# A change to a kernel

A Trainium2 kernel in Tile. Each change is traced through the code before it is run; then its result is given, and at the end why.

## The inputs

From the reference program:

~~~python
kernel_name = 'mk_adj_resnorm_d2_adj_512_bfedf4'
def setup_inputs(seed: int = 0):
    np.random.seed(seed)
    _w = jnp.asarray
    def _rec_inputs():
        import jax
        import jax.numpy as jnp
        _gk = jax.random.key(seed)
        x = -0.0003929 + 0.9999 * jax.random.normal(jax.random.fold_in(_gk, 1), (64, 256, 512), jnp.float32)
        _a = jax.random.bernoulli(jax.random.fold_in(_gk, 2), 0.125, (64, 256, 256))
        _a = jnp.logical_or(_a, jnp.swapaxes(_a, -1, -2))
        _a = jnp.logical_or(_a, jnp.eye(256, dtype=bool))
        _af = _a.astype(jnp.float32)
        _af = _af * jax.random.uniform(jax.random.fold_in(_gk, 3), (64, 256, 256), jnp.float32, 0.05, 1)
        adj = _af
        _nm = jnp.ones((64, 256), dtype=bool)
        nodemask = jnp.where(_nm, 1.0, 0.0).astype(jnp.float32)
        return x, adj, nodemask
    x, adj, nodemask = _rec_inputs()
    def _L0_gnn_setup():
        import jax, jax.numpy as jnp
        import numpy as np
        EPS = 1e-06
        key = jax.random.key(seed)
        k1, k2, k3 = jax.random.split(key, 3)
        B, N, F, O = (8, 4096, 512, 512)
        x = jax.random.normal(k1, (B, N, F), dtype=jnp.float32)
        adj = jax.random.uniform(k2, (B, N, N), dtype=jnp.float32)
        W = jax.random.normal(k3, (O, 2 * F), dtype=jnp.float32) * (1.0 / np.sqrt(2 * F))
        return {'x': x, 'adj': adj, 'W': W}
    _L0_gnn_all = _L0_gnn_setup()
    _L0_gnn_in = {k: v for k, v in _L0_gnn_all.items() if k in ('W', )}
    del _L0_gnn_all
    def _L1_gnn_setup():
        import jax, jax.numpy as jnp
        import numpy as np
        B, N, IN_DIM, ATT_DIM = (2, 8192, 512, 512)
        key = jax.random.key(seed)
        k1, k2, k3, k4 = jax.random.split(key, 4)
        X = jax.random.normal(k1, (B, N, IN_DIM), dtype=jnp.float32)
        adj = jax.random.uniform(k2, (B, N, N), dtype=jnp.float32)
        mask = jnp.ones((B, N), dtype=jnp.float32)
        Wqk = jax.random.normal(k3, (IN_DIM, 2 * ATT_DIM), dtype=jnp.float32) / np.sqrt(IN_DIM)
        Wv = jax.random.normal(k4, (IN_DIM, IN_DIM), dtype=jnp.float32) / np.sqrt(IN_DIM)
        return {'X': X, 'adj': adj, 'mask': mask, 'Wqk': Wqk, 'Wv': Wv}
    _L1_gnn_all = _L1_gnn_setup()
    _L1_gnn_in = {k: v for k, v in _L1_gnn_all.items() if k in ('Wqk', 'Wv', )}
    del _L1_gnn_all
    return {
        "x": x,
        "adj": adj,
        "nodemask": nodemask,
        "L0_gnn_W": _L0_gnn_in["W"],
        "L1_gnn_Wqk": _L1_gnn_in["Wqk"],
        "L1_gnn_Wv": _L1_gnn_in["Wv"],
    }
~~~

## The kernel

This version passes the check below.

~~~python
from collections import deque
from contextlib import ExitStack
import concourse.bass as bass
import concourse.tile as tile
from concourse import mybir
from concourse._compat import with_exitstack
from concourse.masks import make_identity
F32 = mybir.dt.float32
BF16 = mybir.dt.bfloat16
AF = mybir.ActivationFunctionType
OP = mybir.AluOpType
AX = mybir.AxisListType
P = 128
Q = 32
DEG_EPS = 1e-6
LN_EPS = 1e-5
A11, A21, A12, A22 = ((u, v) for u in range(2) for v in range(2))
S1, S2, S3, S4 = range(4)
class Side:
    def __init__(self, pool, name):
        self.pool, self.name = pool, name
        self.a = pool.tile([P, 2, 2, 2, 2, P], F32, name=name)
        self.s = self.i = None
    def open_sums(self):
        self.s = self.pool.tile([P, 2, 4, 2, P], F32, name=self.name + "_s")
        self.i = self.pool.tile([P, 4, 3, P], F32, name=self.name + "_i")
    def block(self, s, ks):
        return self.s[:, ks, s] if isinstance(s, int) else self.a[:, ks, s[0], :, s[1]]
    def chunk(self, s, k, e):
        return self.s[:, k, s, e] if isinstance(s, int) else self.a[:, k, s[0], e, s[1]]
    def first_row(self, k, e):
        return self.a[:, k, :, e, 0]
@with_exitstack
def resnorm_kernel(
    ctx: ExitStack,
    tc: tile.TileContext,
    x: bass.AP,
    x_t: bass.AP,
    adj: bass.AP,
    adj_t: bass.AP,
    mask_t: bass.AP,
    w_t: bass.AP,
    wqk_t: bass.AP,
    wv: bass.AP,
    out: bass.AP,
):
    nc = tc.nc
    B, N, F = x.shape
    A = wqk_t.shape[0] // 2
    NT, NF, NA = N // P, F // P, A // P
    H, HF = NF // 2, F // 2
    NP = B // 2
    assert NT == 2 and NF == 4 and B % 2 == 0
    inv_scale = 1.0 / float(A) ** 0.5
    nc.scalar.preload_act_table_set("natural_log_exp_and_others")
    const = ctx.enter_context(tc.tile_pool(name="const", bufs=1))
    pool = ctx.enter_context(tc.tile_pool(name="pool", bufs=1))
    small = ctx.enter_context(tc.tile_pool(name="small", bufs=4))
    psum = ctx.enter_context(tc.tile_pool(name="psum", bufs=1, space=bass.MemoryType.PSUM))
    dram = ctx.enter_context(tc.tile_pool(name="dram", bufs=2, space=bass.MemoryType.DRAM))
    banks = [[psum.tile([P, F], F32, name=f"bank{2 * n + k}") for k in range(2)] for n in range(4)]
    (adjs, rows, xs, Xs, rdegs, sumsA, sumsM, owns, ys, zs, aggs, vs, x1Ts, scores, columns, rows_d, rows_w,
     probs) = ({} for _ in range(18))
    late_work, spare = deque(), [0.0]
    def tick(us):
        spare[0] = min(spare[0] + us, 1.5)
        while late_work and spare[0] > 0.0:
            cost, work = late_work.popleft()
            spare[0] -= cost
            work()
    def flush():
        while late_work:
            late_work.popleft()[1]()
    def soon(us=0.7):
        spare[0] -= us
    def run(order, **units):
        for name in order.split():
            units[name].pop(0)()
    vector, placed = [None], [None]
    def mm(ps, a, b, start=False):
        i = nc.tensor.matmul(ps, a, b, start=start, stop=True, skip_group_check=True)
        tc.keep_in_program_order(i)
    def first(out, in_):
        return tc.keep_in_program_order(nc.sync.dma_start(out, in_))
    dma = [first]
    def load_adj(j):
        adjs[j] = pool.tile([P, 2, NT, N], F32, name="adj", bufs=2)
        for k in range(2):
            dma[0](adjs[j][:, k], adj_t[2 * j + k].rearrange("(t p) i -> p t i", p=P))
    def load_rows(j):
        rows[j] = pool.tile([P, 2 * NT * F], F32, name="turn")[:, :2 * NT * N].rearrange(
            "p (k t n) -> p k t n", k=2, t=NT)
        for k in range(2):
            dma[0](rows[j][:, k], adj[2 * j + k].rearrange("(t p) j -> p t j", p=P))
    def load_x(j):
        xs[j] = pool.tile([P, 2, NT, F], F32, name="x")
        for k in range(2):
            dma[0](xs[j][:, k], x[2 * j + k].rearrange("(t p) f -> p t f", p=P))
    def load_xT(j):
        Xs[j] = Side(pool, "xT")
        for k in range(2):
            dma[0](Xs[j].a[:, k].rearrange("p h e t n -> p (h e) (t n)"),
                   x_t[2 * j + k].rearrange("(c p) n -> p c n", p=P))
    w0 = const.tile([P, 2 * NF, F], F32, name="w0")
    w1 = const.tile([P, 2 * NF, F], F32, name="w1")
    setup = ExitStack()
    sp = setup.enter_context(tc.tile_pool(name="setup", bufs=1))
    wqk = sp.tile([P, 2 * NA, F], F32, name="wqk")
    for a in range(NA):
        src = wqk_t.rearrange("(h a p) f -> a p h f", p=P, h=2)[a]
        first(wqk.rearrange("p (h a) f -> a p h f", h=2)[a], src)
    w0_of = w_t.rearrange("(k h p) o -> k p h o", p=P, h=H)
    for k in (0, 2):
        first(w0[:, k * H:(k + 1) * H, :], w0_of[k])
    load_xT(0)
    for k in (3, 1):
        first(w0[:, k * H:(k + 1) * H, :], w0_of[k])
    load_adj(0)
    load_rows(0)
    load_x(0)
    mask_sb = const.tile([P, B, NT], F32, name="mask_sb")
    first(mask_sb, mask_t)
    first(w1[:, NF:, :], wv.rearrange("(c p) o -> p c o", p=P))
    dma[0] = nc.sync.dma_start
    ident = const.tile([P, P], F32, name="ident")
    make_identity(nc, ident)
    eps = const.tile([P, 1], F32, name="eps")
    nc.vector.memset(eps, LN_EPS)
    wide = [const.tile([P, Q], F32, name=f"wide{k}") for k in (0, 1)]
    for w in wide:
        nc.vector.memset(w, 0.0)
    ones = const.tile([1, P], BF16, name="ones")
    nc.vector.memset(ones, 1.0)
    def fill(pair):
        for k in range(2):
            mm(pair[k].rearrange("p (a n) -> p a n", n=P), ones,
               ones[:, None, :].to_broadcast([1, F // P, P]), start=True)
    for pair in banks:
        fill(pair)
    def weight_product(c, ps):
        def unit(a):
            def go():
                mm(ps, wqk[:, a, c * P:(c + 1) * P], wqk[:, NA + a, :], start=(a == 0))
                if a == NA - 1:
                    nc.scalar.copy(w1[:, c, :], ps)
                tick(0.85)
            return go
        return [unit(a) for a in range(NA)]
    def weight_sums(w, name):
        b11, b21, b12, b22 = (w[:, k * H:(k + 1) * H, :] for k in range(4))
        t1, t2, t4 = (const.tile([P, H, F], F32, name=f"{name}{k}") for k in (1, 2, 4))
        it = const.tile([P, 3, 3, HF], F32, name=f"{name}i")
        sides = {"B22": b22, "T2": t2, "T3": b12, "T4": t4}
        nc.vector.tensor_sub(t1, b12, b11)
        nc.vector.tensor_sub(t2, b22, t1)
        nc.vector.tensor_sub(b12, b22, b12)
        nc.vector.tensor_sub(t4, b21, t2)
        both = w[:, :NF, :].rearrange("p (h e) f -> p h e f", h=2)
        for b, k in ((both, slice(0, 2)), (t1[:, None], slice(2, 3))):
            c11, c12, c21, c22 = (b[:, :, e, h * HF:(h + 1) * HF] for e in range(2) for h in range(2))
            i1, i2, i4 = (it[:, r, k] for r in range(3))
            nc.vector.tensor_sub(i1, c12, c11)
            nc.vector.tensor_sub(i2, c22, i1)
            nc.vector.tensor_sub(c12, c22, c12)
            nc.vector.tensor_sub(i4, c21, i2)
        for n, (p, b) in enumerate((("P1", b11), ("P2", b21), ("P5", t1))):
            sides[p] = {"B11": b[:, 0, :HF], "B21": b[:, 1, :HF], "B22": b[:, 1, HF:], "T3": b[:, 0, HF:],
                        "T1": it[:, 0, n], "T2": it[:, 1, n], "T4": it[:, 2, n]}
        return sides
    def outer_sums(X, eng, ks=slice(0, 2)):
        if X.s is None:
            X.open_sums()
        a = lambda s: X.block(s, ks)
        eng.tensor_add(a(S1), a(A21), a(A22))
        eng.tensor_sub(a(S2), a(S1), a(A11))
        eng.tensor_sub(a(S3), a(A11), a(A21))
        eng.tensor_sub(a(S4), a(A12), a(S2))
    def inner_sums(X, eng):
        for ks, b in ((slice(0, 2), X.first_row), (slice(2, 3), lambda k, e: X.s[:, k, S1:S1 + 1, e])):
            a11, a12, a21, a22 = (b(k, e) for k in range(2) for e in range(2))
            i = [X.i[:, r, ks] for r in range(4)]
            eng.tensor_add(i[0], a21, a22)
            eng.tensor_sub(i[1], i[0], a11)
            eng.tensor_sub(i[2], a11, a21)
            eng.tensor_sub(i[3], a12, i[1])
    def adj_sums(j):
        a, s = adjs[j], pool.tile([P, 4, 2, P], F32, name="sa", bufs=2)
        a11, a21, a12, a22 = (a[:, :, t, h * P:(h + 1) * P] for t in range(2) for h in range(2))
        nc.gpsimd.tensor_add(s[:, 0], a21, a22)
        nc.gpsimd.tensor_sub(s[:, 1], s[:, 0], a11)
        nc.gpsimd.tensor_sub(s[:, 2], a11, a21)
        nc.gpsimd.tensor_sub(s[:, 3], a12, s[:, 1])
        return {"A11": a11, "A12": a12, "A22": a22, "S1": s[:, 0], "S2": s[:, 1], "S3": s[:, 2], "S4": s[:, 3]}
    def mask_adj(j):
        for k in range(2):
            for t in range(NT):
                nc.scalar.activation(adjs[j][:, k, t], adjs[j][:, k, t], AF.Copy,
                                     scale=mask_sb[:, 2 * j + k, t:t + 1])
    def degrees(j):
        deg = small.tile([P, 2, NT], F32, name="deg")
        r = rows.pop(j)
        for k in range(2):
            for t in range(NT):
                nc.scalar.activation(r[:, k, t], r[:, k, t], AF.Copy, accum_out=deg[:, k, t:t + 1])
        rdegs[j] = small.tile([P, 2, NT], F32, name="rdeg")
        nc.vector.tensor_scalar(rdegs[j], deg, DEG_EPS, None, op0=OP.max)
        nc.vector.reciprocal(rdegs[j], rdegs[j])
    def inner(p, X, sides, w, q, done=lambda fifth: None):
        n, block = {"P1": (0, A11), "P2": (1, A12), "P5": (2, S1)}[p]
        b = sides[p]
        s = lambda r: X.i[:, r, n]
        lo, hi = w[:, :HF], w[:, HF:]
        fifth = small.tile([P, HF], F32, name="fifth", bufs=2)
        def first_two():
            mm(hi, s(0), b["T1"], start=True)
            mm(lo, X.chunk(block, 0, 0), b["B11"])
            nc.scalar.copy(q[0][:, :HF], lo)
            tick(0.85)
        def second():
            mm(lo, s(1), b["T2"])
            nc.scalar.copy(q[0][:, HF:], lo)
            tick(0.43)
        def third():
            mm(lo, s(2), b["T3"])
            nc.scalar.copy(q[1].rearrange("p (h f) -> p h f", h=2),
                           lo[:, None, :].to_broadcast([P, 2, HF]))
            nc.scalar.copy(fifth, hi)
            mm(q[0][:, :HF], X.chunk(block, 0, 1), b["B21"])
            tick(0.85)
        def last_two():
            mm(q[1][:, :HF], X.chunk(block, 1, 1), b["T4"])
            mm(q[0][:, HF:], s(3), b["B22"])
            if p != "P2":
                for k in range(2):
                    nc.vector.tensor_add(q[k][:, HF:], q[k][:, HF:], fifth)
                soon(0.8)
            done(fifth)
            tick(0.85)
        return [first_two, second, third, last_two]
    def add_fifth(to, fifth):
        return nc.vector.tensor_add(to, to, fifth[:, None, :].to_broadcast([P, 2, HF])).ins
    def outer(ps, k, X, slot, b, done=None):
        def unit(e):
            def go():
                mm(ps[k], X.chunk(slot, k, e), b[:, e])
                if e == H - 1 and done:
                    done(k)
                tick(0.85)
            return go
        return [unit(e) for e in range(H)]
    def sums_T(val):
        b11, b12, b21, b22 = (val[:, :, t, h * HF:(h + 1) * HF] for t in range(NT) for h in range(2))
        tv = pool.tile([P, 4, 2, HF], F32, name="tv")
        t1, t2, t3, t4 = (tv[:, r] for r in range(4))
        nc.vector.tensor_sub(t1, b12, b11)
        nc.vector.tensor_sub(t2, b22, t1)
        nc.vector.tensor_sub(t3, b22, b12)
        nc.vector.tensor_sub(t4, b21, t2)
        soon(4.0)
        return {"B11": b11, "B21": b21, "B22": b22, "T1": t1, "T2": t2, "T3": t3, "T4": t4}
    def gather(a, w, dst, u, p5, p2):
        r11, r12, r21, r22 = (dst[:, :, t, h * HF:(h + 1) * HF] for t in range(NT) for h in range(2))
        def twice(ps, s, b, start=True):
            for k in range(2):
                mm(ps[:, k * HF:(k + 1) * HF], a[s][:, k], w[b][:, k], start=start and k == 0)
        def of(ps):
            return ps.rearrange("p (k f) -> p k f", k=2)
        def u1():
            twice(u, "A11", "B11")
            nc.scalar.copy(r11, of(u))
            tick(0.85)
        def g2():
            twice(p2, "A12", "B21")
            nc.vector.tensor_add(r11, of(p2), r11)
            soon()
            tick(0.85)
        def g5():
            twice(p5, "S1", "T1")
            tick(0.85)
        def u2():
            twice(u, "S2", "T2", start=False)
            nc.scalar.copy(r12, of(u))
            tick(0.85)
        def u3():
            twice(u, "S3", "T3", start=False)
            nc.scalar.copy(r22, of(u))
            nc.vector.tensor_add(r22, of(p5), r22)
            soon()
            tick(0.85)
        def g3():
            twice(p5, "S4", "B22", start=False)
            nc.vector.tensor_add(r12, of(p5), r12)
            soon()
            tick(0.85)
        def u4():
            twice(u, "A22", "T4", start=False)
            nc.scalar.copy(r21, of(u))
            tick(0.85)
        return dict(a=[u1], b=[g2], c=[g5], d=[u2], e=[u3], f=[g3], g=[u4])
    def layer_norm(src, mv, n):
        def stats(t):
            st = small.tile([P, 6], F32, name="st")
            nc.vector.bn_stats(st, src[:, t])
            nc.vector.bn_aggr(mv[:, t], st)
        def scale():
            rstd = small.tile([P, n], F32, name="rstd")
            nc.scalar.activation(rstd, mv[:, :, 1], AF.Ln, bias=eps)
            nc.scalar.activation(rstd, rstd, AF.Exp, scale=-0.5)
            shift = small.tile([P, n], F32, name="shift")
            nc.vector.scalar_tensor_tensor(shift, mv[:, :, 0], -1.0, rstd, op0=OP.mult, op1=OP.mult)
            for t in range(n):
                nc.scalar.activation(src[:, t], src[:, t], AF.Identity, bias=shift[:, t:t + 1],
                                     scale=rstd[:, t:t + 1])
        return [(0.8, lambda t=t: stats(t)) for t in range(n)], [(0.2, scale)]
    def norm0(j):
        own, z, rdeg = owns[j], zs.pop(j), rdegs.pop(j)
        x1Ts[j] = Side(pool, "x1T")
        work = []
        def combine(k, t):
            o = own[:, k, t]
            nc.vector.scalar_tensor_tensor(o, z[:, k, t], rdeg[:, k, t:t + 1], o, op0=OP.mult, op1=OP.add)
            nc.vector.scalar_tensor_tensor(o, o, 0.0, xs[j][:, k, t], op0=OP.max, op1=OP.add)
        for k in range(2):
            mv = small.tile([P, NT, 2], F32, name="mv")
            stats, scale = layer_norm(own[:, k], mv, NT)
            for t in range(NT):
                work += [(1.5, lambda k=k, t=t: combine(k, t)), stats[t]]
            work += scale
        if j < NP - 1:
            work.append((0.0, lambda: late_work.extendleft(reversed(transpose_rows(j)))))
        late_work.extend(work)
    def transpose_rows(j):
        sq = pool.tile([P, 2 * NT * F], F32, name="turn").rearrange(
            "p (b k c t q) -> p b k c t q", b=P // Q, k=2, c=NF, t=NT)
        to = x1Ts[j].a.rearrange("f k h e t (a q) -> f (k h e t) a q", q=Q)
        def turn(k, t):
            nc.vector.transpose(sq[:, :, k, :, t].rearrange("p b c q -> p c b q"), owns[j][:, k, t])
        def place():
            for a in range(P // Q):
                for b in range(P // Q):
                    placed[0] = nc.sync.dma_start(
                        to[b * Q:(b + 1) * Q, :, a],
                        sq[a * Q:(a + 1) * Q, b].rearrange("p k c t q -> p (k c t) q")).ins
        return [(0.7, lambda k=k, t=t: turn(k, t)) for k in range(2) for t in range(NT)] + [(0.0, place)]
    def scale_scores(j, to):
        nc.vector.scalar_tensor_tensor(to, scores.pop(j), inv_scale, mask_sb[:, 2 * j:2 * j + 2, :],
                                       op0=OP.mult, op1=OP.mult)
    def send_scores(j):
        w = columns[j] = wide[j % 2]
        scale_scores(j, w[:, :2 * NT].rearrange("p (k t) -> p k t", k=2))
        turned = small.tile([P, Q], F32, name="turned", bufs=2)
        nc.vector.transpose(turned, w)
        soon(0.4)
        d = dram.tile([2 * NT, P], F32, name="d")
        for a in range(P // Q):
            nc.sync.dma_start(d[:, a * Q:(a + 1) * Q], turned[a * Q:a * Q + 2 * NT, :])
        rows_d[j] = d
    def fetch_scores(j):
        row, d = small.tile([P, 2, N], F32, name="row", bufs=1), rows_d.pop(j)
        rows_w[j] = row
        with tc.issue_after(placed[0]):
            nc.sync.dma_start(row, d.rearrange("(k t) p -> k (t p)", k=2).partition_broadcast(P))
    def softmax(j):
        w, row = columns.pop(j), rows_w.pop(j)
        top = small.tile([P, 2], F32, name="top")
        nc.vector.reduce_max(top, row, axis=AX.X, negate=True)
        total = small.tile([P, 2], F32, name="total")
        p = probs[j] = small.tile([P, 2, NT], F32, name="probs", bufs=2)
        for k in range(2):
            nc.scalar.activation(row[:, k], row[:, k], AF.Exp, bias=top[:, k:k + 1],
                                 accum_out=total[:, k:k + 1])
            nc.scalar.activation(p[:, k], w[:, k * NT:(k + 1) * NT], AF.Exp, bias=top[:, k:k + 1])
        nc.vector.reciprocal(total, total)
        nc.vector.tensor_tensor(p, p, total[:, :, None].to_broadcast([P, 2, NT]), op=OP.mult)
    def finish(j):
        v, x1 = vs[j], owns.pop(j)
        work = []
        def add(k, t):
            nc.vector.scalar_tensor_tensor(v[k][:, t], v[k][:, t], probs[j][:, k, t:t + 1], x1[:, k, t],
                                           op0=OP.mult, op1=OP.add)
        def store(k):
            nc.sync.dma_start(out[2 * j + k].rearrange("(t p) f -> p t f", p=P), v[k])
        for k in range(2):
            mv = small.tile([P, NT, 2], F32, name="mv")
            stats, scale = layer_norm(v[k], mv, NT)
            for t in range(NT):
                work += [(0.7, lambda k=k, t=t: add(k, t)), stats[t]]
            work += scale + [(0.0, lambda k=k: store(k))]
        late_work.extend(work)
    def turn_last(X, x1, k, ps):
        for t in range(NT):
            for c in range(NF):
                tc.keep_in_program_order(
                    nc.tensor.transpose(ps[t][:, c * P:(c + 1) * P], x1[:, k, t, c * P:(c + 1) * P], ident))
            copy = nc.scalar.copy if t else nc.vector.tensor_copy
            copy(X.a[:, k, :, :, t].rearrange("p h e m -> p (h e) m"), ps[t].rearrange("p (c m) -> p c m", c=NF))
    def softmax_last(j, k, w, ps):
        wr = ps[0][:1, :N]
        for t in range(NT):
            tc.keep_in_program_order(nc.tensor.transpose(wr[:, t * P:(t + 1) * P], w[:, k, t:t + 1], ident))
        top = small.tile([1, 1], F32, name="top1", bufs=2)
        nc.vector.reduce_max(top, wr, axis=AX.X, negate=True)
        e = small.tile([P, HF], F32, name="fifth", bufs=2)[:1]
        total = small.tile([1, 1], F32, name="total1", bufs=2)
        nc.scalar.activation(e, wr, AF.Exp, bias=top, accum_out=total)
        nc.vector.reciprocal(total, total)
        nc.vector.tensor_scalar(e, e, total, None, op0=OP.mult)
        for t in range(NT):
            tc.keep_in_program_order(
                nc.tensor.transpose(ps[1][:, t:t + 1], e[:, t * P:(t + 1) * P], ident[:1, :1]))
        nc.vector.tensor_copy(probs[j][:, k], ps[1][:, :NT])
    def layer0(j, o, u, y):
        own, yt = owns[j], ys[j]
        def after_p1(fifth):
            for k in range(2):
                nc.scalar.copy(own[:, k, 0], u[k])
        def after_p2(fifth):
            for k in range(2):
                nc.vector.tensor_add(own[:, k, 0], o[k], own[:, k, 0])
            vector[0] = add_fifth(own[:, :, 0, HF:], fifth)
            soon(2.1)
        def after_p6(k):
            nc.scalar.copy(yt[:, k, 0], u[k])
        def after_p7(k):
            nc.scalar.copy(yt[:, k, 1], u[k])
            add = nc.vector.tensor_add(yt[:, k, 1], y[k], yt[:, k, 1])
            if k == 1:
                tc.keep_in_program_order(add)
            vector[0] = add.ins
            soon()
        def after_p4(k):
            nc.scalar.copy(own[:, k, 1], u[k])
        def after_p3(k):
            nc.vector.tensor_add(yt[:, k, 0], y[k], yt[:, k, 0])
            soon()
        return after_p1, after_p2, after_p3, after_p4, None, after_p6, after_p7
    def layer1(j, q, o, u, y):
        v, agg = vs[j], aggs[j]
        sc = scores[j] = small.tile([P, 2, NT], F32, name="scores", bufs=3)
        def dot(a, k, t):
            nc.vector.scalar_tensor_tensor(a, a, 1.0, agg[:, k, t], op0=OP.mult, op1=OP.mult,
                                           accum_out=sc[:, k, t:t + 1])
            soon()
        def after_p1(fifth):
            for k in range(2):
                nc.scalar.copy(q[:, k], u[k])
        def after_p2(fifth):
            for k in range(2):
                nc.vector.tensor_add(q[:, k], o[k], q[:, k])
            add_fifth(q[:, :, HF:], fifth)
            soon(2.1)
        def after_p6(k):
            nc.scalar.copy(v[k][:, 0], u[k])
        def after_p7(k):
            nc.scalar.copy(v[k][:, 1], u[k])
            nc.vector.tensor_add(v[k][:, 1], y[k], v[k][:, 1])
            soon()
        def after_agg():
            for k in range(2):
                dot(q[:, k], k, 0)
        def after_p4(k):
            dot(u[k], k, 1)
        def after_p3(k):
            nc.vector.tensor_add(v[k][:, 0], y[k], v[k][:, 0])
            soon()
        return after_p1, after_p2, after_p3, after_p4, after_agg, after_p6, after_p7
    def pairs(ps, X, slot, b, done):
        return outer(ps, 0, X, slot, b, done) + outer(ps, 1, X, slot, b, done)
    wp = banks[2]
    run("m m m m n n n n", m=weight_product(0, wp[0]), n=weight_product(1, wp[1]))
    W0 = weight_sums(w0, "t0_")
    outer_sums(Xs[0], nc.vector)
    inner_sums(Xs[0], nc.gpsimd)
    sumsA[0] = adj_sums(0)
    degrees(0)
    W1 = None
    pu, py, pf, pw = banks
    open1 = None
    late = None
    for j in range(NP):
        if j == 1:
            setup.close()
            late = ctx.enter_context(tc.tile_pool(name="late", bufs=1))
            W1 = weight_sums(w1, "t1_")
        X = Xs.pop(j)
        owns[j] = pool.tile([P, 2, NT, F], F32, name="own", bufs=3)
        if j > 0:
            load_adj(j)
            sumsA[j] = adj_sums(j)
        u, y, o = pf, pu, py
        if j == 0:
            rest = weight_product(2, py[0]) + weight_product(3, py[1])
            open1 = rest[:6]
        elif j == 1:
            open1 = [lambda: None] * 6
        ys[j] = pool.tile([P, 2, NT, F], F32, name="y")
        a1, a2, a3, a4, _, a6, a7 = layer0(j, o, u, y)
        run("i f i f f i f i", i=inner("P1", X, W0, pw[0], u, a1), f=open1)
        if j > 1:
            send_scores(j - 2)
        p6, p7 = pairs(u, X, S2, W0["T2"], a6), pairs(u, X, S3, W0["T3"], a7)
        run("i f i f p i p i", i=inner("P5", X, W0, pw[1], y), f=open1, p=p6)
        if j > 0:
            flush()
        if j > 1:
            fetch_scores(j - 2)
        if j > 0:
            with tc.issue_after(placed[0]):
                load_x(j)
        if j == 0:
            run("m m", m=rest[6:])
        run("i f i f f i f i", i=inner("P2", X, W0, pw[0], o, a2), f=p6 + p7[:2])
        if j > 0:
            with tc.issue_after(vector[0]):
                outer_sums(x1Ts[j - 1], nc.vector)
                inner_sums(x1Ts[j - 1], nc.gpsimd)
        p4, p3 = pairs(u, X, A22, W0["T4"], a4), pairs(y, X, S4, W0["B22"], a3)
        run("a a b b", a=p7[2:], b=p4)
        if j > 1:
            with tc.issue_after(vector[0]):
                softmax(j - 2)
            soon(1.5)
            finish(j - 2)
        run("c c c c b b", b=p4, c=p3)
        T = sums_T(ys[j])
        if j + 1 < NP:
            load_xT(j + 1)
            load_rows(j + 1)
        zs[j] = pool.tile([P, 2, NT, F], F32, name="z")
        g = gather(sumsA.pop(j), T, zs[j], pw[1], pw[0], o[0])
        if j == 0:
            run("a b c d e f g", **g)
        else:
            u2, o2, y2 = pf, pu, py
            Y = x1Ts.pop(j - 1)
            vs[j - 1] = [late.tile([P, NT, F], F32, name="v", bufs=2) for _ in range(2)]
            aggs[j - 1] = late.tile([P, 2, NT, F], F32, name="agg")
            b1, b2, b3, b4, b5, b6, b7 = layer1(j - 1, ys[j][:, :, 0], o2, u2, y2)
            p2 = inner("P2", Y, W1, o[0], o2, b2)
            h = pairs(u2, Y, S2, W1["T2"], b6)
            run("i a i b i c i d k e h k h g k h f k h", i=inner("P1", Y, W1, o[1], u2, b1), k=p2, h=h, **g)
        flush()
        norm0(j)
        mask_adj(j)
        sumsM[j] = adj_sums(j)
        if j + 1 < NP:
            outer_sums(Xs[j + 1], nc.gpsimd)
            inner_sums(Xs[j + 1], nc.gpsimd)
            degrees(j + 1)
        if j > 0:
            T = sums_T(owns[j - 1])
            g = gather(sumsM.pop(j - 1), T, aggs[j - 1], pw[0], pu[1], pu[0])
            open1 = pairs(u2, Y, A22, W1["T4"], b4) + pairs(y2, Y, S4, W1["B22"], b3)
            run("i a i b i c i d h h e h h g p f p", p=open1, i=inner("P5", Y, W1, pw[1], y2),
                h=pairs(u2, Y, S3, W1["T3"], b7), **g)
            b5()
            pu, pf = pf, pu
    j = NP - 1
    X = x1Ts[j]
    run("f f f f f f", f=open1)
    send_scores(j - 1)
    fetch_scores(j - 1)
    flush()
    T = sums_T(owns[j])
    for k in range(2):
        turn_last(X, owns[j], k, (pf, pw)[k])
        outer_sums(X, nc.vector, slice(k, k + 1))
    inner_sums(X, nc.gpsimd)
    softmax(j - 1)
    finish(j - 1)
    for pair in (pf, pw):
        fill(pair)
    u, o, y = pf, pu, py
    vs[j] = [late.tile([P, NT, F], F32, name="v", bufs=2) for _ in range(2)]
    aggs[j] = late.tile([P, 2, NT, F], F32, name="agg")
    q = pool.tile([P, 2, NT, F], F32, name="y")[:, :, 0]
    b1, b2, b3, b4, b5, b6, b7 = layer1(j, q, o, u, y)
    g = gather(sumsM.pop(j), T, aggs[j], pw[0], o[1], o[0])
    run("i a i b i c i d e f g", i=inner("P1", X, W1, pw[1], u, b1), **g)
    run("i h i h i h i h", i=inner("P5", X, W1, pw[0], y), h=pairs(u, X, S2, W1["T2"], b6))
    run("i h i h i h i h", i=inner("P2", X, W1, pw[1], o, b2), h=pairs(u, X, S3, W1["T3"], b7))
    b5()
    run("h h h h", h=pairs(u, X, A22, W1["T4"], b4))
    w = small.tile([P, 2, NT], F32, name="w", bufs=1)
    scale_scores(j, w)
    run("h h h h", h=pairs(y, X, S4, W1["B22"], b3))
    probs[j] = small.tile([P, 2, NT], F32, name="probs", bufs=2)
    for k in range(2):
        softmax_last(j, k, w, (pw, pu)[k])
    finish(j)
    flush()
def kernel(x, adj, nodemask, L0_gnn_W, L1_gnn_Wqk, L1_gnn_Wv):
    import numpy as np
    import concourse.bacc as bacc
    from concourse.bass_utils import run_bass_kernel_spmd
    B, N, F = x.shape
    nc = bacc.Bacc("TRN2", target_bir_lowering=False, num_devices=1, dynamic_dma_scratch_size=1024)
    given = {
        "x": np.ascontiguousarray(x),
        "x_t": np.ascontiguousarray(np.transpose(x, (0, 2, 1))),
        "adj": np.ascontiguousarray(adj),
        "adj_t": np.ascontiguousarray(np.transpose(adj, (0, 2, 1))),
        "mask_t": np.ascontiguousarray(np.transpose(np.reshape(nodemask, (B, N // P, P)), (2, 0, 1))),
        "w_t": np.ascontiguousarray(np.transpose(L0_gnn_W)),
        "wqk_t": np.ascontiguousarray(np.transpose(L1_gnn_Wqk)),
        "wv": np.ascontiguousarray(L1_gnn_Wv),
    }
    args = [nc.dram_tensor(n, a.shape, mybir.dt.from_np(a.dtype), kind="ExternalInput").ap()
            for n, a in given.items()]
    args.append(nc.dram_tensor("out", (B, N, F), F32, kind="ExternalOutput").ap())
    with tile.TileContext(nc) as tc:
        resnorm_kernel(tc, *args)
    r = run_bass_kernel_spmd(nc, [given], core_ids=[0])
    return r.results[0]["out"]
~~~

## The check

Each version is built for the chip and then run in the instruction-level simulator with its race detector on. The run must end, and the outputs must be finite and agree with the reference within bounds. A version can fail by a data race, a semaphore race, a deadlock, NaN or inf, wrong values, a read of memory that it has not written, or a refusal by the build. The simulator fills memory that was never written with NaN and refuses most reads of bytes that still belong to an earlier tile. Tile gives a tile its slot at its first write; tiles of one tag take their slots in the order in which the code first writes them, while other ready work may be reordered; a deadlock over slots is found when the kernel is built.

## Change 1, to the kernel above

~~~diff
--- before.py
+++ after.py
@@ -76,30 +76,30 @@
     def run(order, **units):
         for name in order.split():
             units[name].pop(0)()
-    vector, placed = [None], [None]
+    vector = [None]
     def mm(ps, a, b, start=False):
         i = nc.tensor.matmul(ps, a, b, start=start, stop=True, skip_group_check=True)
         tc.keep_in_program_order(i)
     def first(out, in_):
         return tc.keep_in_program_order(nc.sync.dma_start(out, in_))
-    dma = [first]
+    send = first
     def load_adj(j):
         adjs[j] = pool.tile([P, 2, NT, N], F32, name="adj", bufs=2)
         for k in range(2):
-            dma[0](adjs[j][:, k], adj_t[2 * j + k].rearrange("(t p) i -> p t i", p=P))
+            first(adjs[j][:, k], adj_t[2 * j + k].rearrange("(t p) i -> p t i", p=P))
     def load_rows(j):
         rows[j] = pool.tile([P, 2 * NT * F], F32, name="turn")[:, :2 * NT * N].rearrange(
             "p (k t n) -> p k t n", k=2, t=NT)
         for k in range(2):
-            dma[0](rows[j][:, k], adj[2 * j + k].rearrange("(t p) j -> p t j", p=P))
+            first(rows[j][:, k], adj[2 * j + k].rearrange("(t p) j -> p t j", p=P))
     def load_x(j):
         xs[j] = pool.tile([P, 2, NT, F], F32, name="x")
         for k in range(2):
-            dma[0](xs[j][:, k], x[2 * j + k].rearrange("(t p) f -> p t f", p=P))
+            first(xs[j][:, k], x[2 * j + k].rearrange("(t p) f -> p t f", p=P))
     def load_xT(j):
         Xs[j] = Side(pool, "xT")
         for k in range(2):
-            dma[0](Xs[j].a[:, k].rearrange("p h e t n -> p (h e) (t n)"),
+            first(Xs[j].a[:, k].rearrange("p h e t n -> p (h e) (t n)"),
                    x_t[2 * j + k].rearrange("(c p) n -> p c n", p=P))
     w0 = const.tile([P, 2 * NF, F], F32, name="w0")
     w1 = const.tile([P, 2 * NF, F], F32, name="w1")
@@ -121,7 +121,6 @@
     mask_sb = const.tile([P, B, NT], F32, name="mask_sb")
     first(mask_sb, mask_t)
     first(w1[:, NF:, :], wv.rearrange("(c p) o -> p c o", p=P))
-    dma[0] = nc.sync.dma_start
     ident = const.tile([P, P], F32, name="ident")
     make_identity(nc, ident)
     eps = const.tile([P, 1], F32, name="eps")
@@ -210,7 +209,7 @@
         b = sides[p]
         s = lambda r: X.i[:, r, n]
         lo, hi = w[:, :HF], w[:, HF:]
-        fifth = small.tile([P, HF], F32, name="fifth", bufs=2)
+        fifth = []
         def first_two():
             mm(hi, s(0), b["T1"], start=True)
             mm(lo, X.chunk(block, 0, 0), b["B11"])
@@ -224,7 +223,8 @@
             mm(lo, s(2), b["T3"])
             nc.scalar.copy(q[1].rearrange("p (h f) -> p h f", h=2),
                            lo[:, None, :].to_broadcast([P, 2, HF]))
-            nc.scalar.copy(fifth, hi)
+            fifth.append(small.tile([P, HF], F32, name="fifth", bufs=3))
+            nc.scalar.copy(fifth[0], hi)
             mm(q[0][:, :HF], X.chunk(block, 0, 1), b["B21"])
             tick(0.85)
         def last_two():
@@ -232,9 +232,9 @@
             mm(q[0][:, HF:], s(3), b["B22"])
             if p != "P2":
                 for k in range(2):
-                    nc.vector.tensor_add(q[k][:, HF:], q[k][:, HF:], fifth)
+                    nc.vector.tensor_add(q[k][:, HF:], q[k][:, HF:], fifth[0])
                 soon(0.8)
-            done(fifth)
+            done(fifth[0])
             tick(0.85)
         return [first_two, second, third, last_two]
     def add_fifth(to, fifth):
@@ -338,9 +338,13 @@
         def place():
             for a in range(P // Q):
                 for b in range(P // Q):
-                    placed[0] = nc.sync.dma_start(
-                        to[b * Q:(b + 1) * Q, :, a],
-                        sq[a * Q:(a + 1) * Q, b].rearrange("p k c t q -> p (k c t) q")).ins
+                    send(to[b * Q:(b + 1) * Q, :, a],
+                         sq[a * Q:(a + 1) * Q, b].rearrange("p k c t q -> p (k c t) q"))
+                if a == 0 and j > 0:
+                    fetch_scores(j - 1)
+            load_x(j + 1)
+            if j + 2 < NP:
+                load_rows(j + 2)
         return [(0.7, lambda k=k, t=t: turn(k, t)) for k in range(2) for t in range(NT)] + [(0.0, place)]
     def scale_scores(j, to):
         nc.vector.scalar_tensor_tensor(to, scores.pop(j), inv_scale, mask_sb[:, 2 * j:2 * j + 2, :],
@@ -351,23 +355,21 @@
         turned = small.tile([P, Q], F32, name="turned", bufs=2)
         nc.vector.transpose(turned, w)
         soon(0.4)
-        d = dram.tile([2 * NT, P], F32, name="d")
-        for a in range(P // Q):
-            nc.sync.dma_start(d[:, a * Q:(a + 1) * Q], turned[a * Q:a * Q + 2 * NT, :])
-        rows_d[j] = d
+        d = rows_d[j] = dram.tile([P, Q], F32, name="d")
+        send(d, turned)
     def fetch_scores(j):
-        row, d = small.tile([P, 2, N], F32, name="row", bufs=1), rows_d.pop(j)
-        rows_w[j] = row
-        with tc.issue_after(placed[0]):
-            nc.sync.dma_start(row, d.rearrange("(k t) p -> k (t p)", k=2).partition_broadcast(P))
+        row = rows_w[j] = small.tile([P, P // Q, 2 * NT * Q], F32, name="row", bufs=1)
+        d = rows_d.pop(j).rearrange("(a c) q -> a c q", c=Q)[:, :2 * NT, :]
+        send(row, d.rearrange("a c q -> a (c q)").partition_broadcast(P))
     def softmax(j):
         w, row = columns.pop(j), rows_w.pop(j)
         top = small.tile([P, 2], F32, name="top")
-        nc.vector.reduce_max(top, row, axis=AX.X, negate=True)
+        rk = row.rearrange("p a (k c) -> p k a c", k=2)
+        vector[0] = nc.vector.reduce_max(top, rk, axis=AX.XY, negate=True).ins
         total = small.tile([P, 2], F32, name="total")
         p = probs[j] = small.tile([P, 2, NT], F32, name="probs", bufs=2)
         for k in range(2):
-            nc.scalar.activation(row[:, k], row[:, k], AF.Exp, bias=top[:, k:k + 1],
+            nc.scalar.activation(rk[:, k], rk[:, k], AF.Exp, bias=top[:, k:k + 1],
                                  accum_out=total[:, k:k + 1])
             nc.scalar.activation(p[:, k], w[:, k * NT:(k + 1) * NT], AF.Exp, bias=top[:, k:k + 1])
         nc.vector.reciprocal(total, total)
@@ -379,7 +381,7 @@
             nc.vector.scalar_tensor_tensor(v[k][:, t], v[k][:, t], probs[j][:, k, t:t + 1], x1[:, k, t],
                                            op0=OP.mult, op1=OP.add)
         def store(k):
-            nc.sync.dma_start(out[2 * j + k].rearrange("(t p) f -> p t f", p=P), v[k])
+            first(out[2 * j + k].rearrange("(t p) f -> p t f", p=P), v[k])
         for k in range(2):
             mv = small.tile([P, NT, 2], F32, name="mv")
             stats, scale = layer_norm(v[k], mv, NT)
@@ -400,7 +402,7 @@
             tc.keep_in_program_order(nc.tensor.transpose(wr[:, t * P:(t + 1) * P], w[:, k, t:t + 1], ident))
         top = small.tile([1, 1], F32, name="top1", bufs=2)
         nc.vector.reduce_max(top, wr, axis=AX.X, negate=True)
-        e = small.tile([P, HF], F32, name="fifth", bufs=2)[:1]
+        e = small.tile([P, HF], F32, name="fifth", bufs=3)[:1]
         total = small.tile([1, 1], F32, name="total1", bufs=2)
         nc.scalar.activation(e, wr, AF.Exp, bias=top, accum_out=total)
         nc.vector.reciprocal(total, total)
@@ -417,15 +419,13 @@
         def after_p2(fifth):
             for k in range(2):
                 nc.vector.tensor_add(own[:, k, 0], o[k], own[:, k, 0])
-            vector[0] = add_fifth(own[:, :, 0, HF:], fifth)
+            add_fifth(own[:, :, 0, HF:], fifth)
             soon(2.1)
         def after_p6(k):
             nc.scalar.copy(yt[:, k, 0], u[k])
         def after_p7(k):
             nc.scalar.copy(yt[:, k, 1], u[k])
             add = nc.vector.tensor_add(yt[:, k, 1], y[k], yt[:, k, 1])
-            if k == 1:
-                tc.keep_in_program_order(add)
             vector[0] = add.ins
             soon()
         def after_p4(k):
@@ -433,9 +433,11 @@
         def after_p3(k):
             nc.vector.tensor_add(yt[:, k, 0], y[k], yt[:, k, 0])
             soon()
-        return after_p1, after_p2, after_p3, after_p4, None, after_p6, after_p7
+        def after_p5(fifth):
+            pass
+        return after_p1, after_p2, after_p3, after_p4, after_p5, after_p6, after_p7
     def layer1(j, q, o, u, y):
-        v, agg = vs[j], aggs[j]
+        agg = aggs[j]
         sc = scores[j] = small.tile([P, 2, NT], F32, name="scores", bufs=3)
         def dot(a, k, t):
             nc.vector.scalar_tensor_tensor(a, a, 1.0, agg[:, k, t], op0=OP.mult, op1=OP.mult,
@@ -450,20 +452,22 @@
             add_fifth(q[:, :, HF:], fifth)
             soon(2.1)
         def after_p6(k):
-            nc.scalar.copy(v[k][:, 0], u[k])
+            nc.scalar.copy(vs[j][k][:, 0], u[k])
         def after_p7(k):
-            nc.scalar.copy(v[k][:, 1], u[k])
-            nc.vector.tensor_add(v[k][:, 1], y[k], v[k][:, 1])
-            soon()
+            nc.scalar.copy(vs[j][k][:, 1], u[k])
+        def after_p5(fifth):
+            for k in range(2):
+                nc.vector.tensor_add(vs[j][k][:, 1], y[k], vs[j][k][:, 1])
+            soon(1.4)
         def after_agg():
             for k in range(2):
                 dot(q[:, k], k, 0)
         def after_p4(k):
             dot(u[k], k, 1)
         def after_p3(k):
-            nc.vector.tensor_add(v[k][:, 0], y[k], v[k][:, 0])
+            nc.vector.tensor_add(vs[j][k][:, 0], y[k], vs[j][k][:, 0])
             soon()
-        return after_p1, after_p2, after_p3, after_p4, after_agg, after_p6, after_p7
+        return after_p1, after_p2, after_p3, after_p4, after_p5, after_p6, after_p7, after_agg
     def pairs(ps, X, slot, b, done):
         return outer(ps, 0, X, slot, b, done) + outer(ps, 1, X, slot, b, done)
     wp = banks[2]
@@ -487,59 +491,57 @@
         if j > 0:
             load_adj(j)
             sumsA[j] = adj_sums(j)
-        u, y, o = pf, pu, py
+        u, y, o = pf, py, pu
+        ys[j] = pool.tile([P, 2, NT, F], F32, name="y")
+        a1, a2, a3, a4, a5, a6, a7 = layer0(j, o, u, y)
+        i = inner("P1", X, W0, pw[0], u, a1)
+        k = inner("P5", X, W0, pw[1], y, a5)
+        m = inner("P2", X, W0, pw[0], o, a2)
+        p, q = pairs(u, X, S2, W0["T2"], a6), pairs(u, X, S3, W0["T3"], a7)
+        r, s = pairs(y, X, S4, W0["B22"], a3), pairs(u, X, A22, W0["T4"], a4)
         if j == 0:
-            rest = weight_product(2, py[0]) + weight_product(3, py[1])
-            open1 = rest[:6]
+            f = weight_product(2, pu[0]) + weight_product(3, pu[1])
+            run("i f k f i f k f i f k i f k f f", i=i, k=k, f=f)
         elif j == 1:
-            open1 = [lambda: None] * 6
-        ys[j] = pool.tile([P, 2, NT, F], F32, name="y")
-        a1, a2, a3, a4, _, a6, a7 = layer0(j, o, u, y)
-        run("i f i f f i f i", i=inner("P1", X, W0, pw[0], u, a1), f=open1)
-        if j > 1:
+            run("i k i k i k i k", i=i, k=k)
+        else:
+            run("i f k f", i=i, k=k, f=open1)
             send_scores(j - 2)
-        p6, p7 = pairs(u, X, S2, W0["T2"], a6), pairs(u, X, S3, W0["T3"], a7)
-        run("i f i f p i p i", i=inner("P5", X, W0, pw[1], y), f=open1, p=p6)
-        if j > 0:
-            flush()
-        if j > 1:
-            fetch_scores(j - 2)
-        if j > 0:
-            with tc.issue_after(placed[0]):
-                load_x(j)
-        if j == 0:
-            run("m m", m=rest[6:])
-        run("i f i f f i f i", i=inner("P2", X, W0, pw[0], o, a2), f=p6 + p7[:2])
-        if j > 0:
-            with tc.issue_after(vector[0]):
-                outer_sums(x1Ts[j - 1], nc.vector)
-                inner_sums(x1Ts[j - 1], nc.gpsimd)
-        p4, p3 = pairs(u, X, A22, W0["T4"], a4), pairs(y, X, S4, W0["B22"], a3)
-        run("a a b b", a=p7[2:], b=p4)
+            run("i f k f i f k i f k", i=i, k=k, f=open1)
+        flush()
+        run("m p p m p p", m=m, p=p)
         if j > 1:
             with tc.issue_after(vector[0]):
                 softmax(j - 2)
             soon(1.5)
             finish(j - 2)
-        run("c c c c b b", b=p4, c=p3)
+        run("m q q q q m", m=m, q=q)
+        if j > 0:
+            with tc.issue_after(vector[0]):
+                outer_sums(x1Ts[j - 1], nc.vector)
+                inner_sums(x1Ts[j - 1], nc.gpsimd)
+            soon(3.4)
+        run("r r r r", r=r)
         T = sums_T(ys[j])
+        zs[j] = pool.tile([P, 2, NT, F], F32, name="z")
+        g = gather(sumsA.pop(j), T, zs[j], pw[1], y[1], y[0])
+        if j == 0:
+            run("s s a b s c d s e g f", s=s, **g)
+        else:
+            u2, o2, y2 = o, pf, y
+            Y = x1Ts.pop(j - 1)
+            aggs[j - 1] = late.tile([P, 2, NT, F], F32, name="agg")
+            b1, b2, b3, b4, b5, b6, b7, b8 = layer1(j - 1, ys[j][:, :, 0], o2, u2, y2)
+            jj = inner("P1", Y, W1, pw[0], u2, b1)
+            k = inner("P2", Y, W1, pw[0], o2, b2)
+            run("s s j a b s j c d s j e k j g k f", s=s, j=jj, k=k, **g)
         if j + 1 < NP:
             load_xT(j + 1)
-            load_rows(j + 1)
-        zs[j] = pool.tile([P, 2, NT, F], F32, name="z")
-        g = gather(sumsA.pop(j), T, zs[j], pw[1], pw[0], o[0])
-        if j == 0:
-            run("a b c d e f g", **g)
-        else:
-            u2, o2, y2 = pf, pu, py
-            Y = x1Ts.pop(j - 1)
+            if j == 0:
+                load_rows(1)
+        flush()
+        if j > 0:
             vs[j - 1] = [late.tile([P, NT, F], F32, name="v", bufs=2) for _ in range(2)]
-            aggs[j - 1] = late.tile([P, 2, NT, F], F32, name="agg")
-            b1, b2, b3, b4, b5, b6, b7 = layer1(j - 1, ys[j][:, :, 0], o2, u2, y2)
-            p2 = inner("P2", Y, W1, o[0], o2, b2)
-            h = pairs(u2, Y, S2, W1["T2"], b6)
-            run("i a i b i c i d k e h k h g k h f k h", i=inner("P1", Y, W1, o[1], u2, b1), k=p2, h=h, **g)
-        flush()
         norm0(j)
         mask_adj(j)
         sumsM[j] = adj_sums(j)
@@ -549,12 +551,13 @@
             degrees(j + 1)
         if j > 0:
             T = sums_T(owns[j - 1])
-            g = gather(sumsM.pop(j - 1), T, aggs[j - 1], pw[0], pu[1], pu[0])
+            g = gather(sumsM.pop(j - 1), T, aggs[j - 1], pw[0], o2[1], o2[0])
+            h, q = pairs(u2, Y, S2, W1["T2"], b6), pairs(u2, Y, S3, W1["T3"], b7)
+            n = inner("P5", Y, W1, pw[1], y2, b5)
             open1 = pairs(u2, Y, A22, W1["T4"], b4) + pairs(y2, Y, S4, W1["B22"], b3)
-            run("i a i b i c i d h h e h h g p f p", p=open1, i=inner("P5", Y, W1, pw[1], y2),
-                h=pairs(u2, Y, S3, W1["T3"], b7), **g)
-            b5()
-            pu, pf = pf, pu
+            run("k h h n k h h a n b q q d n c e q q n g f p p", k=k, h=h, n=n, q=q, p=open1, **g)
+            b8()
+            py, pu = pu, py
     j = NP - 1
     X = x1Ts[j]
     run("f f f f f f", f=open1)
@@ -571,15 +574,17 @@
     for pair in (pf, pw):
         fill(pair)
     u, o, y = pf, pu, py
-    vs[j] = [late.tile([P, NT, F], F32, name="v", bufs=2) for _ in range(2)]
     aggs[j] = late.tile([P, 2, NT, F], F32, name="agg")
     q = pool.tile([P, 2, NT, F], F32, name="y")[:, :, 0]
-    b1, b2, b3, b4, b5, b6, b7 = layer1(j, q, o, u, y)
+    b1, b2, b3, b4, b5, b6, b7, b8 = layer1(j, q, o, u, y)
     g = gather(sumsM.pop(j), T, aggs[j], pw[0], o[1], o[0])
     run("i a i b i c i d e f g", i=inner("P1", X, W1, pw[1], u, b1), **g)
-    run("i h i h i h i h", i=inner("P5", X, W1, pw[0], y), h=pairs(u, X, S2, W1["T2"], b6))
-    run("i h i h i h i h", i=inner("P2", X, W1, pw[1], o, b2), h=pairs(u, X, S3, W1["T3"], b7))
-    b5()
+    flush()
+    vs[j] = [late.tile([P, NT, F], F32, name="v", bufs=2) for _ in range(2)]
+    h, q = pairs(u, X, S2, W1["T2"], b6), pairs(u, X, S3, W1["T3"], b7)
+    run("m h i h m h i h m q i q m q i q", m=inner("P2", X, W1, pw[1], o, b2), h=h, q=q,
+        i=inner("P5", X, W1, pw[0], y, b5))
+    b8()
     run("h h h h", h=pairs(u, X, A22, W1["T4"], b4))
     w = small.tile([P, 2, NT], F32, name="w", bufs=1)
     scale_scores(j, w)
~~~

### Trace

1. Hunks, in order.
- `placed` goes. `dma[0]` becomes `first`, so loads are kept in program order on the sync queue; `send = first`.
- `inner` allocates tag `fifth` in `third`, `bufs=3`.
- `place` sends the 16 block copies and adds `fetch_scores(j - 1)`, `load_x(j + 1)`, `load_rows(j + 2)`.
- `d` becomes `[P, Q]`, `row` becomes `[P, 4, 128]`; `reduce_max` runs over XY.
- `store` uses `first`; `softmax_last` takes `fifth` with `bufs=3`.
- `layer0`/`layer1` gain `after_p5`; `layer1` looks `vs[j]` up late and returns eight callbacks.
- Main loop: banks are `u, y, o = pf, py, pu`, unit strings are new, `py, pu` swap, `vs` is allocated after `flush()`.
- Tail: `vs[j]` after a flush; P2, P5, P6 and P7 share one run string.

2. SBUF total, in bytes per partition. `const`: w0 and w1 32768, weight sums 24576 + 18432, the rest about 1568, giving 77344. `pool`: two Sides 45056, seven 8192 tags 57344, `own` 24576, giving 126976. `late` 16384, where `wqk` stood. `small`: fifth 3072, row 2048, other tags about 1600 with 32-byte padding. The sum is about 227424; 224 KiB less the 1024-byte scratch is 228352. The extra 1024 bytes fit by this count.

3. Scores layout. `nc.vector.transpose(turned, w)` works on 32x32 blocks, so `turned[a*32+c, q] = w[a*32+q, c]`; the Trainium skill's VectorE page gives that block form. All of `d` is written. The fetch takes `c < 4` from each `a`, and `row[p, a, c*32+q]` splits as k = c // 2. `rk` is `[P, 2, 4, 64]`; XY leaves `[P, 2]`. Maximum and sum do not depend on element order. This agrees with `top` and `total`.

4. Can `place(j)` pop `rows_d[j-1]` before `send_scores(j-1)` in iteration j+1? Late work before `place` costs 9.6 for norm0 and 2.8 for turning: 12.4. Spare begins at 1.5 at most and `sums_T` takes 4.0, giving -2.5. The 23 units of the second run tick 19.13 and take back 2.1 + 0.7 + 0.7 + 2.2 + 0.7 + 0.7 = 7.1, leaving 9.53. Units `i f k f` add 3.4 less 0.7: 12.23. That is below 12.4, so `place` follows `send_scores`, and the `flush()` precedes `softmax`. For j=0 no fetch is made. The last fetch, NP-2, is explicit.

5. Slots under the ordered sync queue. `load_x(j+1)` is emitted after both batches of `combine(j)`. In `turn`, `load_rows(j+2)` follows the sends that read `sq`; its `degrees` come at the end of iteration j+1, before `transpose_rows(j+1)` is popped. `place(j)` writes `x1T.a` while leftover S4 units still read the previous Side's `x1T_s`, a separate tag; the A22 units reading `.a` ended with `i f k f`. `fifth` has at most two live. Every new first write follows its predecessor's last access in code order, so no slot cycle appears.

6. Unit counts. j=0: f 8, i 4, k 4. j≥2: f is 2 + 4 = 6, what is left of eight after `p p`. Then m 4, p 4, q 4, r 4, s 4, jj 4, layer-1 k 2 + 2, h 4, n 4, q 4. The tail run: m, h, i, q four each. No list runs dry.

7. PSUM banks at a middle trip. After the swap the new `y` is the old `u2` and the new `o` the old `y2`. P5's first copy goes to `y[0]`, whose A22 product was dotted under `p p`; `y[1]` is written in `third`, after the second `f` has dotted it. The four S4 units on the old `y2` end before `m`. jj and layer-1 P2 share `pw[0]`: P2's `start=True` comes after jj's `third` copied `lo` and `hi`. The gathers use u, p5, p2 = `pw[1], y[1], y[0]`, then `pw[0], o2[1], o2[0]`, all free by then. The Trainium skill's PSUM page says `first_mm` clears the bits of the whole bank; each start here is followed by writes to both halves, so later accumulation onto ScalarE copies still finds set bits.

8. `after_p5` needs `after_p7` first, because it reads and updates `vs[j][k][:, 1]` for both k. In the loop the string is `k h h n k h h a n b q q d n c e q q n ...`: the fourth `q` precedes the fourth `n`. Both halves exist there. Layer 0's P5 callback is empty and its `a7` runs after P5, so that also holds.

9. Same question in the tail: `m h i h m h i h m q i q m q i q`. The `i` units stand at tokens 3, 7, 11, 15, the `q` units at 10, 12, 14, 16. `pairs` orders q as k=0 e=0, k=0 e=1, k=1 e=0, k=1 e=1. So `after_p7(0)` runs at token 12 and `after_p7(1)` at token 16. The fourth `i`, `last_two` with `done = b5`, runs at token 15.

10. Who has written `vs[NP-1][1][:, 1]` at token 15? `vs[j]` was freshly taken from tag `v`. `after_p6(1)` at token 8 wrote only `vs[j][1][:, 0]`. The sole other writer of half 1, `nc.scalar.copy(vs[j][k][:, 1], u[k])`, is one token later in code. The `tensor_add(vs[j][1][:, 1], y[1], vs[j][1][:, 1])` thus takes an operand its tile never wrote; those bytes hold the earlier pair's output from the same slot. Could scheduling put the copy first? The copy overwrites the add's operand and result, so tracked WAR and WAW edges keep it behind the add. The final value would also lose P5 there, but the read comes first.

11. Weighing. Space, score layout, late-work order, slots and bank reuse close. The tail order fault is certain on every schedule: an add reads half of a `v` tile before this tile's first write to that half. The simulator should refuse that read near the end of the run, before the wrong values could be compared.

Verdict before the run: it reads memory that it has not written, or goes out of bounds (chance of passing: 3 in 100).

### Result

The version read memory that it had not written, or went out of bounds.

~~~text
RuntimeError: Attempt to read data for sbuf tensor v_12039 (id: 1733) accessed memory that's potentially conflicting with
  - v_11775 (line 544, id: 1694)
~~~

## Trying a fix

Steps 9 and 10 found this: v_12039 (id 1733) is the tail's v tile for k=1, read by `after_p5` before its half 1 is written; v_11775 (id 1694, line 544) is the tile reported in conflict. Moving the last `q` before the fourth `i` supplies that write.

~~~diff
--- before.py
+++ after.py
@@ -583,5 +583,5 @@
     vs[j] = [late.tile([P, NT, F], F32, name="v", bufs=2) for _ in range(2)]
     h, q = pairs(u, X, S2, W1["T2"], b6), pairs(u, X, S3, W1["T3"], b7)
-    run("m h i h m h i h m q i q m q i q", m=inner("P2", X, W1, pw[1], o, b2), h=h, q=q,
+    run("m h i h m h i h m q i q m q q i", m=inner("P2", X, W1, pw[1], o, b2), h=h, q=q,
         i=inner("P5", X, W1, pw[0], y, b5))
     b8()
~~~

Both `after_p7` copies now precede `after_p5`, so each add reads a written half. The string still holds four each of m, h, i and q. S3 accumulates in `u`, while the last P5 unit writes `y`, so the swap disturbs no sum; no tile is added. The loop's string already has its fourth `q` before its fourth `n`. What remains is a value fault or a race that the early stop hid. Chance of passing: 89 in 100.

The patched version passed the check.

The run confirms that the patched tail reads no unwritten half, and that the early stop hid no later fault that the check finds; the patched version was not run on a chip. The patch gives up only one interleaving place, the last P5 unit between two `q` units.

## Why change 1 failed

The deciding rule, that most reads of bytes of an earlier tile in the slot are refused, this `tensor_add`'s among them, is the simulator's and is stated with the check. In the first kernel `after_p7` did the copy and the add together for each k, which protected these lines. A chip would be harmed too, by the code: the copy would overwrite the sum, so that half would lose the `y[1]` term (not run).

The trace in hindsight. The forecast was right; steps 9 and 10 decided it, with the right tokens and operand. Step 4, "12.23", leaves out `b8()`, whose two `dot` calls take 0.7 each: the figure is 10.83, still below 12.4. Step 10, "The sole other writer of half 1": `finish` and `layer_norm` also write it, both later, so the finding stands. The pass of the patched version, which changes only the string, settles the doubts of steps 2 to 8 for the simulator.

To carry over. When an update that reads and writes a tile moves from a per-k callback into one that covers every k, check in each interleaving string, the tail's as well as the loop's, that the write which the update builds on stands before it for every k.
